# A change to a kernel

A Trainium2 kernel in raw Bass. Each change is traced through the code before it is run; then its result is given, and at the end why.

## The inputs

From the reference program:

~~~python
kernel_name = 'mk_decoder_postln_d2_seqx_r8_8a0f2f'
~~~

The reference program's inputs, by name, type and shape:

~~~text
x: float32 [16, 64, 256]
ctx_2048: float32 [16, 64, 256]
mask_BxS2_ik0: int32 [16, 64]
L0_attn_Wq: float32 [256, 256]
L0_attn_Wk: float32 [64, 256]
L0_attn_Wv: float32 [64, 256]
L0_attn_memory: float32 [64, 64]
L0_attn_memory_norm: float32 [64, 1]
L0_attn_memory_weight: float32 [1]
L0_xattn_Wq: float32 [64, 64]
L0_xattn_bq: float32 [64]
L0_xattn_Wk: float32 [64, 64]
L0_xattn_bk: float32 [64]
L0_xattn_Wv: float32 [64, 64]
L0_xattn_bv: float32 [64]
L0_xattn_Wo: float32 [64, 64]
L0_xattn_bo: float32 [64]
L0_ffn_rw1: float32 [256, 128]
L0_ffn_rw2: float32 [128, 8]
L0_ffn_w1: float32 [8, 256, 1024]
L0_ffn_b1: float32 [8, 1024]
L0_ffn_w2: float32 [8, 1024, 256]
L0_ffn_b2: float32 [8, 256]
L1_attn_Wq: float32 [256, 256]
L1_attn_Wk: float32 [256, 256]
L1_attn_Wv: float32 [256, 256]
L1_attn_Wo: float32 [256, 256]
L1_attn_Wb: float32 [256, 16]
L1_xattn_Wq: float32 [256, 256]
L1_xattn_bq: float32 [256]
L1_xattn_Wk: float32 [256, 256]
L1_xattn_bk: float32 [256]
L1_xattn_Wv: float32 [256, 256]
L1_xattn_bv: float32 [256]
L1_xattn_Wo: float32 [256, 256]
L1_xattn_bo: float32 [256]
L1_xattn_ln_gamma: float32 [256]
L1_xattn_ln_beta: float32 [256]
L1_xattn_residual_scale: float32 []
L1_ffn_gate_weight: float32 [64, 256]
L1_ffn_inv_mapping: int32 [8, 8]
L1_ffn_mask_up_W: float32 [8, 256, 8]
L1_ffn_gate_W: float32 [8, 176, 256]
L1_ffn_gate_qa: float32 [8, 8, 8, 256]
L1_ffn_gate_qb: float32 [8, 8, 176, 8]
L1_ffn_gate_scale: float32 [8, 176]
L1_ffn_up_W: float32 [8, 176, 256]
L1_ffn_up_qa: float32 [8, 8, 8, 256]
L1_ffn_up_qb: float32 [8, 8, 176, 8]
L1_ffn_up_scale: float32 [8, 176]
L1_ffn_down_W: float32 [8, 256, 176]
L1_ffn_down_qa: float32 [8, 8, 8, 176]
L1_ffn_down_qb: float32 [8, 8, 256, 8]
L1_ffn_down_scale: float32 [8, 256]
L1_ffn_sh_gate_W: float32 [352, 256]
L1_ffn_sh_up_W: float32 [352, 256]
L1_ffn_sh_down_W: float32 [256, 352]
~~~

## The kernel

This version passes the check below. Parts that the changes do not touch are left out, as marked.

~~~python
from contextlib import ExitStack
import numpy as np
import concourse.bass as bass
from concourse import mybir
F32 = mybir.dt.float32
F16 = mybir.dt.float16
BF16 = mybir.dt.bfloat16
I32 = mybir.dt.int32
ALU = mybir.AluOpType
ACT = mybir.ActivationFunctionType
AX = mybir.AxisListType
P = 128
B, S, D = 16, 64, 256
NT = B * S // P
KC = D // P
# ... lines 16 to 25 left out
CH, CHUNKS = 16, 4
# ... lines 27 to 31 left out
PACKS = {
    "consts": [("ident", P, (P,)), ("ones", P, (P,)), ("headmask0", P, (H0 // 2,)), ("headmask1", P, (8,)),
# ... lines 34 to 37 left out
               ("before", P, (P,)), ("full_tiles", P, (NT,)), ("tile_no", P, (ROW_TILES,))],
# ... lines 39 to 58 left out
    for name, rows, shape in parts:
# ... lines 60 to 67 left out
    def __init__(self, sem, base=0, before=None):
        self.sem, self.n, self.base, self.before = sem, base, base, before
    def by(self, instruction):
        instruction.then_inc(self.sem, 1)
        self.n += 1
        return self.n
# ... lines 74 to 93 left out
def wide(ap, axis, n):
    v = ap.unsqueeze(axis)
    shape = list(v.shape)
    shape[axis] = n
    return v.to_broadcast(shape)
def build(nc, a):
    ctx = ExitStack()
    with ctx:
# ... lines 102 to 104 left out
        def again(name, old, total):
            renamed.append((name, Signal(old.sem, total, old)))
            return renamed[-1][1]
        ARENA, BEYOND = 48000, 5200
        arena = Arena(ctx.enter_context(nc.sbuf_tensor("arena", [P, ARENA + BEYOND], F32)), ARENA)
        psum = ctx.enter_context(nc.psum_tensor("psum", [P, 8 * BANK], F32))
        def bank(i, n=1):
            return psum[:, i * BANK:(i + n) * BANK]
# ... lines 113 to 190 left out
        bx_ps, ptx_ready, pvx_done, onx_ready, otx_ps, otx_sb, ontx_ps, ontx_sb, yx_ps, yx_read = (
            signal(n) for n in ("bx_ps", "ptx_ready", "pvx_done", "onx_ready", "otx_ps", "otx_sb", "ontx_ps", "ontx_sb",
                                "yx_ps", "yx_read"))
# ... lines 194 to 200 left out
        both = arena.take(E0, NT + 2)
# ... lines 202 to 205 left out
        earlier = arena.take(E0, NT + 2)
# ... lines 207 to 252 left out
        r1_ps, r1_sb, lg_ps, p_exp, p_sub = (
            signal(n) for n in ("r1_ps", "r1_sb", "lg_ps", "p_exp", "p_sub"))
        marks_ready, cnt_ps, wc_ready, wct_ps, wct_sb = (
            signal(n) for n in ("marks_ready", "cnt_ps", "wc_ready", "wct_ps", "wct_sb"))
        b1_gelu, ce_ps, b1_spread, ceb_sb, const_read = (
            signal(n) for n in ("b1_gelu", "ce_ps", "b1_spread", "ceb_sb", "const_read"))
# ... lines 259 to 283 left out
        ti1, nd1 = arena.take(2, CH, CHUNKS * CH), arena.take(CH, CHUNKS * CH)
# ... lines 285 to 288 left out
        kbt1 = [arena.take(B, CHUNKS, 32), ctok.rearrange("p j d -> p (j d)").rearrange("p (b c i) -> p b c i", c=CHUNKS, i=32)]
# ... lines 290 to 305 left out
        na1 = arena.take(CHUNKS, B * KC, P)
        sq1 = kw1 = na1[:, CHUNKS - 1, B * KC - 4:, :].rearrange("p u x -> p (u x)").rearrange("p (a d) -> p a d", a=2)
        end1_at = arena.at
        arena.at = na1_at
        tst1, rm1 = arena.take(B * KC, CHUNKS * CH), arena.take(4, BANK)
# ... lines 311 to 322 left out
        flat_xt = xt.rearrange("p k n -> p (k n)")
        turns1 = [[kp1[:, e, k, 0:2 * D] for k in range(KC)] for e in range(2)]
# ... lines 325 to 331 stand in the diff
         ot1_sb, y1_ps, y1_read, blank1) = (signal(n) for n in (
             "pj1_ps", "pj1_sb", "ss_part", "ss_ready", "ss_std", "bz_exp", "turned1", "tr1_ps", "ft_sb",
# ... lines 334 to 344 left out
        na_dve = again("na_dve", otx_ps, B)
        nd1_ps = again("nd1_ps", r1_ps, 2)
        nd1_sb = again("nd1_sb", r1_sb, 2)
# ... lines 348 to 353 stand in the diff
        unit_pool = again("unit_pool", p_sub, 1)
        rest_ps = again("rest_ps", wct_ps, 1)
        rm1_ready = again("rm1_ready", wct_sb, 4)
        solve_ps = again("solve_ps", cnt_ps, 2)
        xv_act = again("xv_act", ce_ps, 1)
        raw_sb = again("raw_sb", ceb_sb, 1)
# ... lines 360 to 372 left out
        GROUPS, W_ORDER = 4, [*range(NT, 2 * NT), *range(NT)]
        UNITS = B * KC // GROUPS
        SOLVES = CHUNKS * GROUPS
        def invert1(engine, do, step, g):
            inv = ti1[:, g, :, :].rearrange("p j (c i) -> p j c i", c=CHUNKS)
# ... lines 378 to 388 stand in the diff
                                        op=ALU.add), ti1_ready[g] if j == CH - 2 else step)
        GROUP_ORDER = (2, 3, 0, 1)
        def group_units(t, q):
            return xv1.rearrange("p (s m q) x -> p s m q x", s=GROUPS, q=4)[:, GROUP_ORDER[t % GROUPS], :, q, :]
# ... lines 393 to 518 left out
        def _(sp):
# ... lines 520 to 535 left out
            sp.dma_start(a["rows"].rearrange("(j p) d -> p j d", p=P), x).then_inc(rows_out.sem, 16)
# ... lines 537 to 570 left out
            units = xv1.rearrange("p (j i k) x -> p j i (k x)", j=NT, i=2)
            for i in range(2):
                for n in range(CHUNKS):
                    at = S * i + CH * n
                    sp.dma_start(units[32 * n:32 * n + CH, :, i, :], vz1[at:at + CH, :, 0:D]).then_inc(xv1_in.sem, 16)
            for part, (first, end) in enumerate(((0, CH), (CH, KC * B - 4))):
                sp.wait_ge(na_act.sem, na_act.base + end // 2)
                sp.wait_ge(na_dve.sem, na_dve.base + end // 2)
                for chunk in range(1, CHUNKS):
                    rows = slice(32 * chunk, 32 * chunk + CH)
                    sp.dma_start(na1[rows, 0, first:end, :], na1[rows, chunk, first:end, :]).then_inc(gather_dma.sem, 16)
                sp.wait_ge(gather_dma.sem, gather_dma.base + 48 * (part + 1))
            for g in (1, 0):
                mine = a["inverse"][g * P:(g + 1) * P]
                sp.wait_ge(ti1_ready[g].sem, 1)
# ... lines 586 to 592 stand in the diff
            sp.dma_start(w_x1, a["w_xattn1"]).then_inc(loaded["w_xattn1"].sem, 16)
            sp.wait_ge(solve_ps.sem, solve_ps.base + SOLVES)
            sp.dma_start(k5.rearrange("p k n -> p (k n)"), a["kept"][0]).then_inc(k5_in.sem, 16)
# ... lines 596 to 636 left out
        def _(pool):
            def do(instruction, s=pool_step):
                pool.wait_ge(s.sem, s.by(instruction))
# ... lines 640 to 672 left out
            do(last, b1_spread)
# ... lines 674 to 705 left out
            pool.tensor_copy(ident1, c["ident"])
# ... lines 707 to 715 left out
            for m in range(CH):
                pool.memset(ti1.rearrange("p g j (c i) -> p g j c i", c=CHUNKS)[:, :, m, :, m], 1.0)
            do(pool.tensor_copy(spread1[0:32, :].rearrange("p (h i) -> p h i", i=CH), wide(c["ident"][0:32, 0:CH], 1, 8)))
            do(pool.tensor_copy(in_order1.rearrange("p (c i) -> p c i", i=CH),
# ... lines 720 to 738 stand in the diff
                do(pool.tensor_tensor(out=sm, in0=raw1(W_ORDER[n]).rearrange("p (h t) -> p h t", t=S),
                                      in1=wide(mx1[:, n % 2, :], 2, S), op=ALU.subtract), sm_pool)
            pool.wait_ge(rest_ps.sem, rest_ps.base + 2 * 3 * GROUPS)
# ... lines 742 to 745 left out
            pool.wait_ge(solve_ps.sem, solve_ps.base + SOLVES)
# ... lines 747 to 754 left out
            for i in range(4):
# ... lines 756 to 759 left out
                for r in range(2):
                    rows = slice(64 * r, 64 * r + 64)
# ... lines 762 to 772 left out
            for n in range(STEPS):
# ... lines 774 to 776 left out
                cols = slice(half * BANK, (half + 1) * BANK)
                for i, (kind, rows) in enumerate((("g", slice(0, P)), ("silu", slice(64, 64 + TAIL)))):
# ... lines 779 to 782 left out
        def _(pe):
            ident = c["ident"]
            def keep_clock(count, spare, eye=ident):
                for _ in range(count):
                    pe.matmul(bank(spare), eye, wide(eye, 1, BANK // P), start=True, stop=True)
            def turn_x(use, tiles=range(NT)):
                for j in tiles:
# ... lines 790 to 793 left out
                    for k in range(KC):
                        last = pe.transpose(bank(t % 2)[:, k * P:(k + 1) * P], x[:, j, k * P:(k + 1) * P], ident)
# ... lines 796 to 834 left out
            def replicate(u):
# ... lines 836 to 839 left out
                for g in range(2):
                    for i, w in enumerate((c["rep"], c["rep_turned"])):
                        for p in range(2):
                            rows = slice(64 * p, 64 * p + 64)
                            last = pe.matmul(replicated(u, p)[:, g * D:(g + 1) * D], w[rows, g, :], qr[rows, u % 2, i, :],
                                             start=(i == 0), stop=(i == 1), tile_position=(64 * p, 0), skip_group_check=True)
# ... lines 846 to 859 left out
            def scores0(b):
# ... lines 861 to 863 left out
                for pair in range(2):
                    for r in range(2):
                        for e in range(2):
                            rows = slice(64 * e + 32 * r, 64 * e + 32 * r + 32)
                            last = pe.matmul(bank(2 * (b % 2) + r)[64 * e:64 * e + 64, pair * D:(pair + 1) * D],
                                             q0[rows, pair, b * S:(b + 1) * S],
                                             kb0[rows, b, :, :].rearrange("p h t -> p (h t)"), start=True, stop=True,
                                             tile_position=(64 * e + 32 * r, 64 * e), skip_group_check=True)
                s0_ps.by(last)
            def memory0(j):
                if j >= 4 and j % 2 == 0:
                    pe.wait_ge(mem_read.sem, j - 2)
                for pair in range(2):
                    for e in range(2):
                        rows = slice(64 * e, 64 * e + 64)
                        at = (j % 2) * 130 + pair * 65
                        last = pe.matmul(bank(2 + 4 * (j // 2 % 2) + e)[:, at:at + 65], sig0[rows, pair, j * P:(j + 1) * P],
                                         a0["mem"][rows, :], start=True, stop=True, tile_position=(64 * e, 0),
                                         skip_group_check=True)
                mem_ps.by(last)
            def turn_scores0(b):
# ... lines 885 to 887 left out
                for r in range(2):
                    for pair in range(2):
                        for n in range(2):
                            at = (2 * r + pair) * D + n * P
                            to = (2 * r + n) * D + pair * P
                            last = pe.transpose(bank(4, 2)[:, to:to + P], sm0[:, b % 2, at:at + P], ident)
                t0_ps.by(last)
            def values0(b):
# ... lines 896 to 900 left out
                for q in range(4):
                    last = pe.matmul(bank(6)[32 * q:32 * q + 32, (b % 2) * D:(b % 2 + 1) * D], vb0[:, b, q, :],
                                     pt0[:, b % 2, q, :], start=True, stop=True, tile_position=(0, 32 * q),
                                     skip_group_check=True)
                o0_ps.by(last)
            def turn_out0(j):
# ... lines 907 to 909 left out
                for g in range(NQ):
                    last = pe.transpose(bank(7)[:, g * P:(g + 1) * P], ov0[:, j % 2, g, :], ident)
# ... lines 912 to 954 left out
            keep_clock(4, 3)
            def head_rows(h):
                return 32 * (h % 4), 32 * (h % 4) + 32, h // 4
            def first_scores_x(u, tc):
                b, h = divmod(u, HX)
# ... lines 960 to 974 left out
            def keys_by_queries(b, h, n, sc):
                r0, r1, g = head_rows(h)
                pe.matmul(bank(2 + 2 * (n % 2) + h % 2)[:, sc * D:(sc + 1) * D],
                          stack["k"][r0:r1, b, g, sc * P:(sc + 1) * P], stack["q"][r0:r1, b, g, :],
                          start=(sc == 0), stop=False, tile_position=(r0, 0), skip_group_check=True)
            def less_max(b, h, n):
                r0, _, _ = head_rows(h)
                return pe.matmul(bank(2 + 2 * (n % 2) + h % 2), selm[r0:r0 + 32, h, :],
                                 wide(nmtx[r0:r0 + 32, b % 2, :], 1, 2), start=False, stop=True,
                                 tile_position=(r0, 0), skip_group_check=True)
            def pair_x(n):
                b, p = divmod(n, PAIRS)
# ... lines 987 to 1015 left out
            def turn_out_x(b):
# ... lines 1017 to 1019 left out
                for tc in range(2):
                    last = pe.transpose(bank(7)[:, tc * P:(tc + 1) * P], otx[:, b % 2, tc * P:(tc + 1) * P], ident)
                otx_ps.by(last)
            def turn_back_x(b):
                pe.wait_ge(onx_ready.sem, b + 1)
                for tc in range(2):
                    last = pe.transpose(bank(7)[0:S, D + tc * P:D + (tc + 1) * P], onx[:, b % 2, tc, :], ident)
# ... lines 1027 to 1030 left out
            for u in range(NT, 2 * NT + 1):
                if u < 2 * NT:
                    project(u)
                if u == NT + 1:
                    keep_clock(1, 3)
                if u > NT:
                    replicate(u - 1)
            keep_clock(3, 3)
            pe.wait_ge(st_ready.sem, 4 * NT)
            pe.wait_ge(selm_ready.sem, 2)
            for u in range(2 * LEAD):
                for tc in range(2):
                    first_scores_x(u, tc)
                keep_clock(1, 5, ident16)
                if u == HX:
                    turn_max(0)
            for b in range(B + 1):
                for p in range(PAIRS):
# ... lines 1049 to 1056 left out
                    if b == B and p >= 1:
                        keep_clock(2, 5, ident16)
# ... lines 1059 to 1086 left out
            def turn_rows(r):
# ... lines 1088 to 1092 left out
                for k in range(KC):
                    last = pe.transpose(bank(6 + r % 2)[:, k * P:(k + 1) * P], xs[:, r % 2, k * P:(k + 1) * P], ident)
                xst_ps.by(last)
            def const_rows(half):
                pe.wait_ge(ceb_sb.sem, 1)
                pe.wait_ge(xst_sb.sem, xst_sb.base + 2 * half + 4)
                for q in range(4):
                    rows, b, at = slice(32 * q, 32 * q + 2 * E0), (2, 3, 6, 7)[q], (0, 0, D, D)[q]
# ... lines 1101 to 1103 left out
            def up(r):
                pe.wait_ge(w1_in[r % 2].sem, w1_in[r % 2].base + 32 * (r // 2 + 1))
                pe.wait_ge(xst_sb.sem, xst_sb.base + r + 1)
                for n in range(2):
                    if r >= 1:
                        pe.wait_ge(hid_ready.sem, hid_ready.base + 2 * (r - 1) + n + 1)
                    for i in range(4):
                        features = slice((4 * n + i) * P, (4 * n + i + 1) * P)
# ... lines 1112 to 1141 left out
            pe.wait_ge(b1_spread.sem, 1)
# ... lines 1143 to 1164 left out
            keep_clock(2, 7)
            pe.wait_ge(wc_ready.sem, 1)
            for i in range(2):
                for q in range(4):
                    last = pe.matmul(bank(0)[32 * q:32 * q + 2 * E0, i * P:(i + 1) * P], weight_c[:, 4 * i + q, :], ident,
# ... lines 1170 to 1235 left out
            def turn_heads1(j):
# ... lines 1237 to 1239 left out
                for half, parts in enumerate(((qk1[:, j, 0:D], kw1[:, j % 2, :]), (qk1[:, j, D:2 * D],))):
                    if j >= 1:
                        pe.wait_ge(ft_sb.sem, 2 * (j - 1) + half + 1)
                    for n, src in enumerate(parts):
                        for k in range(KC):
                            last = pe.transpose(bank(6 + half)[:, (2 * n + k) * P:(2 * n + k + 1) * P],
                                                src[:, k * P:(k + 1) * P], ident)
                    tr1_ps.by(last)
            def free_key_bank(n):
                if n < 6:
                    return
                m, r = divmod(n - 6, 4)
                if r < 2:
                    pe.wait_ge(na_act.sem, na_act.base + 2 * m + r + 1)
                else:
                    pe.wait_ge(na_dve.sem, na_dve.base + 2 * m + r - 1)
            def keys_by_keys(m):
# ... lines 1257 to 1259 left out
                for u in range(4):
                    b, k = 2 * m + u // 2, u % 2
                    at = slice(b * S, (b + 1) * S)
# ... lines 1263 to 1269 stand in the diff
                        if u == 3:
                            g1_ps.by(last)
# ... lines 1272 to 1280 stand in the diff
                if j < NT:
                    turn_heads1(j)
                if j >= 1:
# ... lines 1284 to 1301 stand in the diff
                    pe.matmul(bank(4 + 2 * (n % 2) + g), ident1, wide(causal1, 1, 8), start=True, stop=False,
                              skip_group_check=True)
                for i in range(2):
                    at = slice((2 * j + i) * S, (2 * j + i + 1) * S)
                    for k in range(KC):
                        for r in range(2):
                            to = ((i * KC + k) * 2 + r) * S
                            for quad in range(4):
                                g, e = divmod(quad, 2)
                                rows = slice(32 * quad, 32 * quad + 32)
                                last = pe.matmul(bank(4 + 2 * (n % 2) + g)[64 * e:64 * e + 64, to:to + S], qt1[rows, k, at],
                                                 kwp1[r][rows, k, at], start=False, stop=True,
                                                 tile_position=(32 * quad, 64 * e), skip_group_check=True)
                a1_ps.by(last)
            def turn_probs1(n):
# ... lines 1317 to 1319 left out
                for i in range(4):
                    last = pe.transpose(bank(6 + n % 2)[:, i * P:(i + 1) * P], sm1[:, n % 2, i * P:(i + 1) * P],
                                        ident)
                pt_ps.by(last)
# ... lines 1324 to 1334 stand in the diff
                    n = 2 * t + m
                    if n >= 4:
                        pe.wait_ge(rm1_ready.sem, rm1_ready.base + n - 3)
                    for q in range(4):
                        u = UNITS * group + 4 * m + q
                        lhs = na1[rows, chunk, u, :] if chunk else spread1
                        last = pe.matmul(bank(n % 4)[:, q * P:(q + 1) * P], lhs, xv1[rows, u, :], start=True, stop=True)
                    rest_ps.by(last)
            def solved_chunk(t):
                chunk, group = divmod(t, GROUPS)
                group = GROUP_ORDER[group]
# ... lines 1346 to 1352 stand in the diff
                        u = UNITS * group + 4 * m + q
                        last = pe.matmul(bank(4 + t % 2)[32 * q:32 * q + CH, m * P:(m + 1) * P],
                                         tst1[:, u, chunk * CH:(chunk + 1) * CH],
                                         rm1[:, (2 * t + m) % 4, q * P:(q + 1) * P], start=True, stop=True,
                                         tile_position=(0, 32 * q))
                solve_ps.by(last)
            pe.wait_ge(causal_ready.sem, causal_ready.base + 1)
            for n in range(NT):
# ... lines 1361 to 1377 stand in the diff
                    pe.wait_ge(vb1_sb.sem, b // 4 - 1)
                for r in range(2):
                    last = pe.matmul(bank(6 + b // 4 % 2)[64 * r:64 * r + 64, (b % 4) * P:(b % 4 + 1) * P],
                                     in_order1,
# ... lines 1382 to 1397 left out
            def turn_out1(j):
# ... lines 1399 to 1401 left out
                for k in range(KC):
                    last = pe.transpose(bank(2 + j % 2)[:, k * P:(k + 1) * P], on1[:, j % 2, k * P:(k + 1) * P],
                                        ident)
# ... lines 1405 to 1413 left out
            def scores5(j):
# ... lines 1415 to 1417 left out
                for i in range(2):
                    b = 2 * j + i
                    for k in range(KC):
                        for r in range(2):
                            for quad in range(4):
                                g, e = divmod(quad, 2)
                                rows, at = slice(32 * quad, 32 * quad + 32), ((i * KC + k) * 2 + r) * S
                                last = pe.matmul(bank(2 + 2 * (j % 2) + g)[64 * e:64 * e + 64, at:at + S],
                                                 kb5[rows, b, k, r, :], q5[rows, k, b * S:(b + 1) * S], start=True, stop=True,
                                                 tile_position=(32 * quad, 64 * e), skip_group_check=True)
# ... lines 1428 to 1438 left out
            def turn_out5(j):
# ... lines 1440 to 1442 left out
                for k in range(KC):
                    last = pe.transpose(bank(0)[:, k * P:(k + 1) * P], on5[:, j % 2, k * P:(k + 1) * P], ident)
# ... lines 1445 to 1479 left out
            for j in range(NT + 2):
# ... lines 1481 to 1486 left out
                if j == NT + 1:
                    keep_clock(3, 5)
# ... lines 1489 to 1500 left out
            def fuse_in(n):
# ... lines 1502 to 1505 left out
                cols = slice(half * BANK, (half + 1) * BANK)
                for k in range(KC):
                    bank_free(pe, (("x", k), n))
                for k in range(KC):
                    rows = slice(64 * k, 64 * k + 64)
# ... lines 1511 to 1541 left out
            def outputs(n):
# ... lines 1543 to 1546 left out
                for i in range(2):
                    for u in range(2):
                        cols = slice(u * D, (u + 1) * D)
# ... lines 1550 to 1553 left out
                for t in range(4):
                    pe.matmul(tile_sum(4 * half + t), h6[:, half, t * P:(t + 1) * P], e["dw"], start=False, stop=False,
                              skip_group_check=True)
                pe.wait_ge(mid_dve.sem, mid_dve.base + by_dve[key] + 1)
                for t in range(4):
                    out6_ps.by(pe.matmul(tile_sum(4 * half + t), ha6[:, half, t * P:(t + 1) * P], e["dwx"], start=False,
                                         stop=(n >= STEPS - 2), skip_group_check=True))
            pe.wait_ge(loaded["w_ffn1"].sem, 16)
            keep_clock(6, 5)
# ... lines 1563 to 1570 left out
            def shared_down(n, tiles):
                pe.wait_ge(sh_h.sem, sh_h.base + len(SHARED) * (n + 1))
                for t in tiles:
                    for c4, rows in enumerate(SHARED):
                        last = pe.matmul(tile_sum(4 * n + t), hs6[0:rows, c4, t * P:(t + 1) * P],
                                         f1["shd"][0:rows, c4, :], start=(t % 2 == 0 and c4 == 0), stop=False,
                                         skip_group_check=True)
# ... lines 1578 to 1581 left out
            for j in range(NT):
                last = pe.transpose(bank(6 + j // 4)[0:E1, (j % 4) * P:(j % 4 + 1) * P], prob6[:, j, :], ident)
# ... lines 1584 to 1595 left out
            for j in range(NT):
                last = pe.transpose(bank(6 + j // 4)[0:FX * KX + FX, (j % 4) * P:(j % 4 + 1) * P], mt6[:, j, :], ident)
# ... lines 1598 to 1616 left out
        def _(act):
            def do(instruction, s=act_step):
                act.wait_ge(s.sem, s.by(instruction))
            def copy_xt(use, tiles=range(NT)):
                for j in tiles:
                    t = (use - 1) * NT + j
                    act.wait_ge(xt_ps.sem, t + 1)
                    xt_sb.by(act.activation(xt[:, :, j * P:(j + 1) * P],
                                            bank(t % 2)[:, 0:D].rearrange("p (k n) -> p k n", k=KC), ACT.Copy))
            def ln_sqrt(part, lo=0, hi=NT):
                act.wait_ge(ln_var.sem, norm_no[part] + 1)
# ... lines 1628 to 1632 left out
            def table_of(function):
                do(act.activation(spare[:, 0:1], c["ident"][:, 0:1], function))
            def keep_project0(u):
                n, pair = PROJECT0[u]
                act.wait_ge(q_ps.sem, u + 1)
                at = slice(n * BANK, (n + 1) * BANK)
                q_sb.by(act.activation(kt0[:, at] if pair is None else q0[:, pair, at], bank(2 + u % 2), ACT.Copy))
            def hi_part(u):
                for p in range(2):
# ... lines 1642 to 1644 left out
                    hi_ready.by(act.activation(hi16[:, u % 2, p, :], replicated(u, p), ACT.Copy))
            def keep_v0(i):
# ... lines 1647 to 1651 left out
                for r in range(2):
                    rows = slice(64 * r, 64 * r + 64)
# ... lines 1654 to 1660 left out
            for u in range(NT + 1):
                if u < 4:
                    keep_project0(u + 2)
                if u >= 1:
# ... lines 1665 to 1671 stand in the diff
            vx_sb.by(act.activation(bo_x, bank(0)[:, 0:1], ACT.Identity, bias=x0["bo"]))
            act.wait_ge(pool_step.sem, 7)
            for n in range(NT):
# ... lines 1675 to 1678 left out
                vx_sb.by(act.activation(dst, src.rearrange("p a (x h c) -> p a x h c", h=2, c=DHX), ACT.Copy))
# ... lines 1680 to 1685 left out
            def keep_values0(b):
# ... lines 1687 to 1691 left out
                ov0_sb.by(act.activation(ov0[:, b // 2 % 2, :, (b % 2) * S:(b % 2 + 1) * S],
                                         bank(6)[:, (b % 2) * D:(b % 2 + 1) * D].rearrange("p (g s) -> p g s", g=NQ), ACT.Copy))
# ... lines 1694 to 1703 left out
            def copy_max(b):
# ... lines 1705 to 1707 left out
                nmtx_sb.by(act.activation(nmtx[:, b % 2, :], bank(6).bitcast(BF16)[:, 2 * D:3 * D], ACT.Copy))
            def copy_out(b):
# ... lines 1710 to 1712 left out
                otx_sb.by(act.activation(otx[:, b % 2, :], bank(6)[:, 0:D], ACT.Copy))
            def copy_back(b):
# ... lines 1715 to 1717 left out
                ontx_sb.by(act.activation(ontx[0:S, b % 2, :], bank(7)[0:S, D:2 * D], ACT.Copy))
# ... lines 1719 to 1750 left out
            for q in range(4):
                rows = slice(32 * q, 32 * q + 2 * E0)
                wct_sb.by(act.activation(wct[rows, 0:2 * P], bank(0)[rows, 0:2 * P], ACT.Copy))
# ... lines 1754 to 1769 left out
            def keep_v5(i):
                act.wait_ge(v5_ps.sem, i + 1)
                v5_sb.by(act.activation(v_kept[:, 4 * i:4 * i + 4, :].rearrange("p b x -> p (b x)"), bank(4 + i % 2), ACT.Copy))
# ... lines 1773 to 1785 left out
            for j in range(NT):
# ... lines 1787 to 1792 left out
                pj1_sb.by(act.activation(vz1[:, j, :], bank(3 + 2 * (j % 2))[:, 0:D + H1], ACT.Copy))
# ... lines 1794 to 1799 left out
            def keep_products(m):
                for r in range(2):
# ... lines 1802 to 1808 stand in the diff
                    act.activation(qt1[:, :, j * P:(j + 1) * P], bank(6)[:, 0:D].rearrange("p (k t) -> p k t", k=KC),
                                   ACT.Copy)
                    if j == 0:
                        act.wait_ge(pads_blank.sem, pads_blank.base + 2)
                    for k in range(KC):
                        last = act.activation(
                            kbt1[k][:, 2 * j:2 * j + 2, :, 0:CH].rearrange("p b c i -> p (b c) i"),
                            bank(6)[:, D + k * P:D + (k + 1) * P].rearrange("p (a i) -> p a i", i=CH), ACT.Copy)
# ... lines 1817 to 1823 left out
                if j >= 1:
                    keep_products(j - 1)
# ... lines 1826 to 1836 stand in the diff
                        last = act.activation(
                            kwp1[e][:, k, j * P:(j + 1) * P].rearrange("p (a i) -> p a i", i=CH),
# ... lines 1839 to 1841 left out
            act.wait_ge(xv1_in.sem, xv1_in.base + 16 * 2 * CHUNKS)
            for n in range(2 * NT):
                act.wait_ge(a1_ps.sem, n // 2 + 1)
                raw_sb.by(act.activation(raw1(W_ORDER[n]), bank(4 + 2 * (n // 2 % 2) + n % 2), ACT.Copy))
            def exp1(n):
                if n < POOL_FROM:
                    act.wait_ge(sm_ready.sem, n + 1)
                else:
                    act.wait_ge(sm_pool.sem, sm_pool.base + n - POOL_FROM + 1)
                sm_exp.by(act.activation(sm1[:, n % 2, :], sm1[:, n % 2, :], ACT.Exp, scale=float(DH1) ** -0.5))
            def keep_probs(n):
# ... lines 1853 to 1855 left out
                        act.wait_ge(ti1_out[g].sem, 16)
                pt_sb.by(act.activation(pt1[:, W_ORDER[n], :], bank(6 + n % 2), ACT.Copy))
# ... lines 1858 to 1864 stand in the diff
            for n in range(2):
                exp1(n)
            for t in range(SOLVES + 1):
                if t >= 1:
                    keep_solved(t - 1)
                if t < SOLVES:
# ... lines 1871 to 1874 left out
            for j in range(NT):
# ... lines 1876 to 1878 left out
                ot1_sb.by(act.activation(ot1[:, j % 2, :, :], bank(2 + j % 2)[:, 0:D]
                                         .rearrange("p (k t) -> p k t", k=KC), ACT.Copy))
# ... lines 1881 to 1894 left out
            def copy_out5(j):
# ... lines 1896 to 1898 left out
                ot5_sb.by(act.activation(ot5[:, j % 2, :, :], bank(0)[:, 0:D]
                                         .rearrange("p (k t) -> p k t", k=KC), ACT.Copy))
# ... lines 1901 to 1933 left out
            for i in range(2):
                act.wait_ge(wd6_ps.sem, wd6_ps.base + i + 1)
                wd6_sb.by(act.activation(wd6[0:E1, i * BANK:(i + 1) * BANK], bank(6 + i)[0:E1, :], ACT.Copy))
# ... lines 1937 to 1939 left out
            for i in range(2):
                act.wait_ge(wt6_ps.sem, wt6_ps.base + i + 1)
                wt6_sb.by(act.activation(wt6[0:FX * KX + FX, i * BANK:(i + 1) * BANK], bank(6 + i)[0:FX * KX + FX, :],
                                         ACT.Copy))
            shared_silu(1, parts6[1:])
            for n in range(STEPS):
                for i, (kind, src, dst) in enumerate((("g", slice(0, P), slice(0, P)),
                                                      ("t", slice(0, TAIL), slice(64, 64 + TAIL)))):
# ... lines 1948 to 1963 left out
        def _(dve):
            def do(instruction, s=dve_step):
                dve.wait_ge(s.sem, s.by(instruction))
# ... lines 1967 to 1979 left out
            def over_std(part, lo, hi):
                dve.wait_ge(ln_std.sem, norm_no[part] + 1)
# ... lines 1982 to 1989 left out
            def normalise(part, use):
                add_eps(0, NT)
                over_std(part, 0, NT)
# ... lines 1993 to 2048 left out
            dve.wait_ge(loaded["consts"].sem, 16)
            for u in range(NT + 1):
                if u < NT:
# ... lines 2052 to 2058 stand in the diff
            for m in range(2):
                memory_out0(m)
            softmax0(0)
# ... lines 2062 to 2077 left out
            def row_max(u):
                b, h = divmod(u, HX)
# ... lines 2080 to 2099 left out
            def add_x(b):
                j, half = b // 2, slice(64 * (b % 2), 64 * (b % 2) + 64)
# ... lines 2102 to 2108 left out
            do(dve.tensor_copy(ident16, c["ident"]), selm_ready)
# ... lines 2110 to 2179 left out
            for half in range(2):
                mine = slice(half * NT, (half + 1) * NT)
# ... lines 2182 to 2221 left out
            def add_const(half):
                dve.wait_ge(const_ps.sem, const_ps.base + half + 1)
                for i, at in enumerate((0, D)):
                    tiles = slice(4 * half + 2 * i, 4 * half + 2 * i + 2)
# ... lines 2226 to 2286 left out
            dve.wait_ge(v5_out.sem, 16)
            def keep_last_products(m):
# ... lines 2289 to 2295 stand in the diff
                    dve.wait_ge(tr1_ps.sem, 2 * (j - 1))
                key = qk1[:, j, D:2 * D].rearrange("p (h c) -> p h c", c=DH1)
# ... lines 2298 to 2304 left out
            dve.wait_ge(na_act.sem, na_act.base + 2 * NT)
            for chunk in (1, 3):
# ... lines 2307 to 2313 stand in the diff
                if n >= 2:
                    dve.wait_ge(pt_ps.sem, n - 1)
                sm = sm1[:, n % 2, :].rearrange("p (h t) -> p h t", t=S)
                scores = raw1(W_ORDER[n]).rearrange("p (h t) -> p h t", t=S)
                if n >= POOL_FROM:
                    if n >= POOL_FROM + 2:
                        dve.wait_ge(sm_pool.sem, sm_pool.base + n - POOL_FROM - 1)
# ... lines 2321 to 2325 left out
            def own_heads(t):
                for m in range(2):
                    n = 2 * t + m
                    dve.wait_ge(rest_ps.sem, rest_ps.base + n + 1)
                    if n >= 4:
                        dve.wait_ge(solve_ps.sem, solve_ps.base + n // 2 - 1)
                    do(dve.tensor_tensor(out=rm1[:, n % 4, :].rearrange("p (u h v) -> p u h v", u=4, h=8),
                                         in0=bank(n % 4).rearrange("p (u h v) -> p u h v", u=4, h=8),
# ... lines 2334 to 2343 stand in the diff
                src = bank(6 + i % 2).rearrange("p (q c) -> p q c", c=DH1)
                dst = vb1[:, 4 * i:4 * i + 4, :, :].rearrange("p b q (r c) -> p (b q) r c", r=2)
                dve.tensor_copy(dst[0:64, :, 0, 0:DH1], src[0:64, :, :])
# ... lines 2347 to 2384 left out
            for first in (32, 64):
                for at in range(first, 96, 32):
                    rows = slice(at, at + 32)
# ... lines 2388 to 2445 left out
            def shared_hidden(m):
                n, c4 = divmod(m, len(SHARED))
# ... lines 2448 to 2520 left out
            def hidden6(n, i):
                kind, src, rows = (("u", slice(0, P), P), ("t", slice(64, 64 + TAIL), TAIL))[i]
# ... lines 2523 to 2535 left out
            def down_ranks6(n):
                half = n % 2
                dve.wait_ge(mid_ps.sem, mid_ps.base + ring[("d", 0), n] + 1)
                for u in range(2):
                    cols, rows = slice(u * D, (u + 1) * D), slice(64 * u, 64 * u + 64)
# ... lines 2541 to 2575 left out
def constants():
# ... lines 2577 to 2579 left out
    k["ident"] = np.eye(P, dtype=n)
# ... lines 2581 to 2594 left out
    term = r % 32 // 8
    k["lo_q"] = -(term >= 2).astype(n)[:, None]
    k["lo_k"] = -(term % 2 == 1).astype(n)[:, None]
# ... lines 2598 to 2613 left out
def packed(parts, arrays):
    out = []
    for name, rows, shape in parts:
        part = np.asarray(arrays[name], dtype=np.float32).reshape(rows, -1)
        out.append(np.concatenate([part, np.zeros((P - rows, part.shape[1]), np.float32)]))
    return np.ascontiguousarray(np.concatenate(out, 1))
def chunks(w, rows=P):
# ... lines 2621 to 2706 left out
    for name, rows in (("rows", B * S), ("returned", 2 * B * S + ROW_TILES * P)):
# ... lines 2708 to 2713 left out
~~~

## The check

Each version is built for the chip and then run in the instruction-level simulator with its race detector on. The run must end, and the outputs must be finite and agree with the reference within bounds. A version can fail by a data race, a semaphore race, a deadlock, NaN or inf, wrong values, a read of memory that it has not written, or a refusal by the build. The simulator fills memory that was never written with NaN and refuses most reads of bytes that still belong to an earlier tile.

## Change 1, to the kernel above

~~~diff
--- before.py
+++ after.py
@@ -325,7 +325,7 @@
         sm1 = flat_xt[:, 0:4 * D].rearrange("p (a d) -> p a d", a=2)
         term1 = flat_xt[:, 4 * D:5 * D]
         in_order1 = flat_xt[:, 6 * D:6 * D + S]
-        POOL_FROM = 6
+        POOL_FROM = 2
         spread1 = std1.rearrange("p j h -> p (j h)")
         (pj1_ps, pj1_sb, ss_part, ss_ready, ss_std, bz_exp, turned1, tr1_ps, ft_sb, kb1_ready, a1_ps,
          sm_ready, sm_exp, pt_ps, pt_sb, vb1_ps, vb1_sb, o1_ps, on1_ready, ot1_ps,
@@ -348,6 +348,7 @@
         gather_dma = again("gather_dma", yx_ps, B)
         gather_last = again("gather_last", yx_read, B)
         parity_act = again("parity_act", p_exp, 1)
+        xv_dve = again("xv_dve", b1_spread, 1)
         mx_ready = again("mx_ready", lanes_ready, 2)
         sm_pool = again("sm_pool", marks_ready, 2)
         ti1_blank = again("ti1_blank", lg_ps, 1)
@@ -378,11 +379,15 @@
             if g == 0:
                 less = nd1.rearrange("p j (c i) -> p j c i", c=CHUNKS)
             else:
-                less = bank(0, 2).rearrange("p (i c j) -> p j c i", i=CH, c=CHUNKS)
-            terms = (term1, bank(2))[g]
+                less = bank(0, 4).rearrange("p (i w) -> p i w", i=CH)[:, :, 0:S]
+                less = less.rearrange("p i (c j) -> p j c i", c=CHUNKS)
+            spares = bank(0).rearrange("p (c w) -> p c w", c=CHUNKS)[:, :, S:2 * S]
             for j in range(CH - 1):
                 n = CH - 1 - j
-                term = terms[:, 0:(j + 1) * CHUNKS * n].rearrange("p (m c i) -> p m c i", c=CHUNKS, i=n)
+                if g == 0:
+                    term = term1[:, 0:(j + 1) * CHUNKS * n].rearrange("p (m c i) -> p m c i", c=CHUNKS, i=n)
+                else:
+                    term = spares[:, :, 0:(j + 1) * n].rearrange("p c (m i) -> p m c i", i=n)
                 do(engine.tensor_tensor(out=term, in0=wide(less[:, j, :, j + 1:CH], 1, j + 1),
                                         in1=wide(inv[:, 0:j + 1, :, j], 3, n), op=ALU.mult))
                 do(engine.tensor_tensor(out=inv[:, 0:j + 1, :, j + 1:CH], in0=inv[:, 0:j + 1, :, j + 1:CH], in1=term,
@@ -586,7 +591,7 @@
                 sp.dma_start(mine, ti1[:, g, :, :].rearrange("p j x -> p (j x)")).then_inc(ti1_out[g].sem, 16)
                 sp.wait_ge(ti1_out[g].sem, 16)
                 if g == 1:
-                    sp.wait_ge(nd1_ps.sem, nd1_ps.base + 4)
+                    sp.wait_ge(nd1_ps.sem, nd1_ps.base + 8)
                 sp.dma_start(tst1[:, g * CH:(g + 1) * CH, :], mine.rearrange("(u h) (j x) -> (h j) u x", h=8, j=CH))\
                   .then_inc(tst1_in[g].sem, 16)
             sp.wait_ge(a1_ps.sem, NT)
@@ -720,19 +725,21 @@
                                 c["ident"].rearrange("p (c w) -> p c w", c=CHUNKS)[:, :, 0:CH]), ti1_blank)
             for j in range(2, 4):
                 keys_by_parity(j)
-            pool.wait_ge(nd1_sb.sem, nd1_sb.base + 2)
+            pool.wait_ge(nd1_sb.sem, nd1_sb.base + 4)
             invert1(pool, do, pool_step, 0)
-            pool.wait_ge(nd1_ps.sem, nd1_ps.base + 4)
+            pool.wait_ge(nd1_ps.sem, nd1_ps.base + 8)
             for group in GROUP_ORDER:
                 units = slice(UNITS * group, UNITS * group + UNITS)
                 do(pool.tensor_copy(na1[32:64, 1, units, :].rearrange("p u (h i) -> p (u h) i", i=CH),
                                     wide(c["ident"][32:64, 32:32 + CH], 1, UNITS * 8)), unit_pool)
                 do(pool.memset(na1[64:96, 1, units, :], 0.0), unit_pool)
-            for chunk in (2, 3):
-                rows = slice(32 * chunk, 32 * chunk + 32)
-                do(pool.tensor_copy(na1[rows, chunk, :, :].rearrange("p u (h i) -> p (u h) i", i=CH),
-                                    wide(c["ident"][rows, 32 * chunk:32 * chunk + CH], 1, B * KC * 8)), unit_pool)
             for n in range(POOL_FROM, 2 * NT):
+                if n < POOL_FROM + 2 * GROUPS:
+                    chunk, group = divmod(n - POOL_FROM + 2 * GROUPS, GROUPS)
+                    rows = slice(32 * chunk, 32 * chunk + 32)
+                    units = slice(UNITS * GROUP_ORDER[group], UNITS * GROUP_ORDER[group] + UNITS)
+                    do(pool.tensor_copy(na1[rows, chunk, units, :].rearrange("p u (h i) -> p (u h) i", i=CH),
+                                        wide(c["ident"][rows, 32 * chunk:32 * chunk + CH], 1, UNITS * 8)), unit_pool)
                 pool.wait_ge(mx_ready.sem, mx_ready.base + n - POOL_FROM + 1)
                 pool.wait_ge(pt_ps.sem, n - 1)
                 sm = sm1[:, n % 2, :].rearrange("p (h t) -> p h t", t=S)
@@ -1263,7 +1270,7 @@
                     for r in range(4):
                         rows = slice(32 * r, 32 * r + 32)
                         last = pe.matmul(
-                            bank((4 * m + r) % 6).rearrange("p (c u e i) -> p c u e i", c=CHUNKS, u=4, e=2)[:, :, u, :, :],
+                            bank((4 * m + r + 2) % 6).rearrange("p (c u e i) -> p c u e i", c=CHUNKS, u=4, e=2)[:, :, u, :, :],
                             kbt1[k][rows, b, :, :].rearrange("p c i -> p (c i)"),
                             kp1[rows, :, k, at].rearrange("p e (c i) -> p c e i", i=CH),
                             start=True, stop=True, tile_position=(32 * r, 0), skip_group_check=True)
@@ -1272,9 +1279,9 @@
             def turn_diagonal(g, banks):
                 rows = na1[:, 0, :, :].rearrange("p u (h i) -> p (u h) i", i=CH)
                 for i in range(CH):
-                    last = pe.matmul(bank(banks[i // 8])[:, i % 8 * S:(i % 8 + 1) * S], rows[:, g * P:(g + 1) * P, i],
-                                     in_order1, start=True, stop=True, skip_group_check=True)
-                    if i % 8 == 7:
+                    last = pe.matmul(bank(banks[i // 4])[:, i % 4 * P:(i % 4 + 1) * P], rows[:, g * P:(g + 1) * P, i],
+                                     wide(in_order1, 1, 2), start=True, stop=True, skip_group_check=True)
+                    if i % 4 == 3:
                         nd1_ps.by(last)
             keep_clock(8, 0)
             for j in range(NT + 1):
@@ -1284,18 +1291,18 @@
                     keys_by_keys(j - 1)
             pe.wait_ge(gather_dma.sem, gather_dma.base + 48)
             pe.wait_ge(ti1_blank.sem, ti1_blank.base + 1)
-            turn_diagonal(0, (6, 7))
+            turn_diagonal(0, range(4, 8))
             pe.wait_ge(gather_dma.sem, gather_dma.base + 96)
             pe.wait_ge(gather_last.sem, gather_last.base + 3)
-            turn_diagonal(1, range(2))
+            turn_diagonal(1, range(4))
             def scores1(n):
                 j = W_ORDER[2 * n] // 2
                 if j < 4:
                     pe.wait_ge(kb1_ready.sem, j + 1)
                 else:
                     pe.wait_ge(parity_act.sem, parity_act.base + j - 3)
-                if n == 1:
-                    pe.wait_ge(nd1_sb.sem, nd1_sb.base + 2)
+                if n < 2:
+                    pe.wait_ge(nd1_sb.sem, nd1_sb.base + 2 * n + 2)
                 if n >= 2:
                     pe.wait_ge(raw_sb.sem, raw_sb.base + 2 * (n - 2) + 2)
                 for g in range(2):
@@ -1324,11 +1331,12 @@
             def rest_of_chunk(t):
                 chunk, group = divmod(t, GROUPS)
                 if chunk:
-                    pe.wait_ge(xv_act.sem, xv_act.base + 4 * (t - GROUPS) + 4)
+                    pe.wait_ge(xv_act.sem, xv_act.base + 3 * (t - GROUPS) + 3)
+                    pe.wait_ge(xv_dve.sem, xv_dve.base + t - GROUPS + 1)
                     if chunk == 1:
                         pe.wait_ge(unit_pool.sem, unit_pool.base + 2 * group + 2)
                     else:
-                        pe.wait_ge(unit_pool.sem, unit_pool.base + 2 * GROUPS + chunk - 1)
+                        pe.wait_ge(unit_pool.sem, unit_pool.base + GROUPS * chunk + group + 1)
                 rows = slice(0, (P, 96, 96, P)[chunk])
                 group = GROUP_ORDER[group]
                 for m in range(2):
@@ -1346,7 +1354,8 @@
                 if t in (0, GROUPS // 2):
                     pe.wait_ge(tst1_in[group // 2].sem, 16)
                 if t >= 2:
-                    pe.wait_ge(xv_act.sem, xv_act.base + 4 * (t - 2) + 4)
+                    pe.wait_ge(xv_act.sem, xv_act.base + 3 * (t - 2) + 3)
+                    pe.wait_ge(xv_dve.sem, xv_dve.base + t - 1)
                 for m in range(2):
                     pe.wait_ge(rm1_ready.sem, rm1_ready.base + 2 * t + m + 1)
                     for q in range(4):
@@ -1361,17 +1370,20 @@
                 scores1(n)
             pe.wait_ge(ti1_ready[1].sem, 1)
             pe.wait_ge(xv1_in.sem, xv1_in.base + 16 * 2 * CHUNKS)
-            pe.wait_ge(raw_sb.sem, raw_sb.base + 2 * NT)
             for t in range(SOLVES + 1):
                 if t < SOLVES:
                     rest_of_chunk(t)
+                if t == 0:
+                    pe.wait_ge(raw_sb.sem, raw_sb.base + 2 * NT)
                 if t == 1:
                     keep_clock(2, 5)
                 if t >= 1:
                     solved_chunk(t - 1)
                 if t < SOLVES:
                     turn_probs1(t)
-            pe.wait_ge(xv_act.sem, xv_act.base + 4 * SOLVES)
+            keep_clock(2, 2)
+            pe.wait_ge(xv_act.sem, xv_act.base + 3 * SOLVES)
+            pe.wait_ge(xv_dve.sem, xv_dve.base + SOLVES)
             pe.wait_ge(pt_sb.sem, 2 * NT)
             for b in range(B):
                 if b >= 8 and b % 4 == 0:
@@ -1665,7 +1677,7 @@
                     hi_part(u - 1)
                 if 5 <= u < 7:
                     keep_v0(u - 5)
-                if u == 7:
+                if u == 5:
                     act.wait_ge(q_sb.sem, 6)
                     elu_exp.by(act.activation(sig0, q0, ACT.Exp))
             act.wait_ge(vx_ps.sem, 1)
@@ -1802,7 +1814,7 @@
                     act.wait_ge(g1_ps.sem, g1_ps.base + 4 * m + r + 1)
                     na_act.by(act.activation(
                         na1[:, :, 4 * m:4 * m + 4, 32 * r:32 * r + 32],
-                        bank((4 * m + r) % 6).rearrange("p (c u x) -> p c u x", c=CHUNKS, u=4), ACT.Copy))
+                        bank((4 * m + r + 2) % 6).rearrange("p (c u x) -> p c u x", c=CHUNKS, u=4), ACT.Copy))
             for j in range(NT + 1):
                 if j < NT:
                     act.wait_ge(tr1_ps.sem, 2 * j + 1)
@@ -1826,11 +1838,12 @@
             act.wait_ge(na_act.sem, na_act.base + 2 * NT)
             act.wait_ge(na_dve.sem, na_dve.base + 2 * NT)
             gather_last.by(act.activation(na1[64:96, 0, B * KC - 4:, :], na1[64:96, 2, B * KC - 4:, :], ACT.Copy))
-            for half in range(2):
-                act.wait_ge(nd1_ps.sem, nd1_ps.base + half + 1)
+            for part in range(4):
+                act.wait_ge(nd1_ps.sem, nd1_ps.base + part + 1)
                 nd1_sb.by(act.activation(
-                    nd1.rearrange("p j (c i) -> p i c j", c=CHUNKS)[:, 8 * half:8 * half + 8, :, :],
-                    bank(6 + half).rearrange("p (i c j) -> p i c j", i=8, c=CHUNKS), ACT.Copy))
+                    nd1.rearrange("p j (c i) -> p i c j", c=CHUNKS)[:, 4 * part:4 * part + 4, :, :],
+                    bank(4 + part).rearrange("p (i w) -> p i w", i=4)[:, :, 0:S].rearrange("p i (c j) -> p i c j", c=CHUNKS),
+                    ACT.Copy))
             for j in range(4, NT):
                 for k in range(KC):
                     for e in range(2):
@@ -1858,7 +1871,7 @@
             def keep_solved(t):
                 chunk = t // GROUPS
                 act.wait_ge(solve_ps.sem, solve_ps.base + t + 1)
-                for q in range(4):
+                for q in range(3):
                     xv_act.by(act.activation(group_units(t, q)[32 * chunk:32 * chunk + CH],
                                              bank(4 + t % 2)[32 * q:32 * q + CH, 0:D].rearrange("p (m x) -> p m x", m=2),
                                              ACT.Copy))
@@ -2052,7 +2065,7 @@
                     rope_x(u)
                 if u >= 1:
                     stack_x(u - 1)
-                if u == 7:
+                if u == 6:
                     dve.wait_ge(elu_exp.sem, 1)
                     do(dve.tensor_scalar(sig0, sig0, 1.0, -1.0, ALU.min, ALU.add))
                     do(dve.tensor_tensor(out=sig0, in0=q0, in1=sig0, op=ALU.max), elu_ready)
@@ -2289,7 +2302,7 @@
                 for r in (2, 3):
                     dve.wait_ge(g1_ps.sem, g1_ps.base + 4 * m + r + 1)
                     na_dve.by(dve.tensor_copy(na1[:, :, 4 * m:4 * m + 4, 32 * r:32 * r + 32],
-                                              bank((4 * m + r) % 6).rearrange("p (c u x) -> p c u x", c=CHUNKS, u=4)))
+                                              bank((4 * m + r + 2) % 6).rearrange("p (c u x) -> p c u x", c=CHUNKS, u=4)))
                 dve.wait_ge(na_dve.sem, na_dve.n)
             for j in range(NT):
                 if j >= 2:
@@ -2307,7 +2320,7 @@
                 rows = slice(32 * chunk, 32 * chunk + 32)
                 do(dve.tensor_copy(na1[rows, 0, B * KC - 4:, :], na1[rows, chunk, B * KC - 4:, :]), gather_last)
             dve.wait_ge(ti1_blank.sem, ti1_blank.base + 1)
-            dve.wait_ge(nd1_ps.sem, nd1_ps.base + 4)
+            dve.wait_ge(nd1_ps.sem, nd1_ps.base + 8)
             invert1(dve, do, dve_step, 1)
             def softmax1(n):
                 dve.wait_ge(raw_sb.sem, raw_sb.base + n + 1)
@@ -2334,10 +2347,17 @@
                                          in1=wide(wide(c["headmask1"], 2, DH1), 1, 4), op=ALU.mult), rm1_ready)
             for n in range(2):
                 softmax1(n)
+            def keep_last_solved(t):
+                dve.wait_ge(solve_ps.sem, solve_ps.base + t + 1)
+                xv_dve.by(dve.tensor_copy(group_units(t, 3)[32 * (t // GROUPS):32 * (t // GROUPS) + CH],
+                                          bank(4 + t % 2)[96:96 + CH, 0:D].rearrange("p (m x) -> p m x", m=2)))
             for t in range(SOLVES):
                 own_heads(t)
+                if t >= 1:
+                    keep_last_solved(t - 1)
                 if t + 2 < 2 * NT:
                     softmax1(t + 2)
+            keep_last_solved(SOLVES - 1)
             for i in range(4):
                 dve.wait_ge(vb1_ps.sem, i + 1)
                 dve.wait_ge(blank1.sem, 3)
~~~

### Trace

1. Hunks in order.
- `POOL_FROM` 6 to 2.
- `xv_dve` added on the semaphore of `b1_spread`, base 1.
- `invert1`: for g=1, `less` spans banks 0-3 at pitch 128, and the terms go in the spare columns of bank 0.
- SP waits for `nd1_ps` 8.
- Pool: `nd1_sb` 4, `nd1_ps` 8; the chunk 2 and 3 identity copies are split by group inside the softmax loop.
- `keys_by_keys` banks become `(4 * m + r + 2) % 6`, likewise in the ACT and DVE readers.
- `turn_diagonal`: four rows per bank, each doubled; banks 4-7 for g=0, 0-3 for g=1.
- `scores1` waits per n.
- `xv_act` counts 3 per solve, `xv_dve` 1.
- The `raw_sb` wait moves after `rest_of_chunk(0)`; `keep_clock(2, 2)` added.
- The ELU steps move earlier.
- ACT copies nd1 in four parts; `keep_solved` takes three quadrants and DVE takes the fourth.

2. `xv_dve`: old total 1 comes from `do(last, b1_spread)`, and PE waits for that 1 before the later phase. DVE increments 16 times (t=0..15), reaching base+16, which is what `xv_dve.base + SOLVES` asks. The count agrees.

3. `invert1` for g=1: `less` has 16 rows of 128 columns, 2048 fp32, four banks. The spares are columns 64..127 of each of four slots in bank 0. A term needs (j+1)(15-j) columns per chunk: 15 at j=0, 64 at j=7, 15 at j=14, so 64 just fits and never meets `less` in columns 0..63. The multiply has one PSUM input (`less`) and one SBUF input (`inv`); the add has SBUF `inv` and PSUM `term`. VectorE may take one tensor from PSUM, so both are legal. Pool runs g=0 only, with `nd1` and `term1` in SBUF.

4. `turn_diagonal`: 16 rows, four to a bank, give four increments a call, hence 4 then 8. `wide(in_order1, 1, 2)` supplies 128 columns, matching the output. ACT reads `bank(4 + part)` after part+1; g=1 accounts for 5..8. The waits for 4 and 8 fit.

5. Do the rotated key banks stay free of each other? With n = 4m+r the bank is (n+2)%6, still repeating after six, and `free_key_bank(n)` waits for the reader of n-6. First trip m=0: banks 2,3,4,5. m=3 (n=12..15): 2,3,4,5. m=7 (n=28..31): 0,1,2,3. Within this loop each reuse has its wait.

6. What do banks 4 and 5 hold when the loop ends? n=26 is (28%6)=4 and n=27 is (29%6)=5: m=6, r=2 and 3. Their reader is DVE: `for r in (2, 3)` in `keep_last_products(6)`, whose copies make `na_dve` base+13 and base+14.

7. Which `na_dve` values has PE required by then? `free_key_bank` goes to n=31. n=28 and 29 give divmod 5,2 and 5,3, so `na_dve` base+11 and base+12. n=30 and 31 give 6,0 and 6,1, which are `na_act` waits. The highest is base+12, short of 13 and 14.

8. Does the gather close it? PE next waits for `gather_dma.base + 48`. SP issues those DMAs after `na_act.base + end // 2` and `na_dve.base + end // 2` with end=CH=16: base+8, meaning m=0..3. The base+14 wait belongs to SP's second part (end=28), reflected only in `gather_dma.base + 96`, which PE awaits after `turn_diagonal(0, range(4, 8))`. So 48 does not close it.

9. Does `ti1_blank` close it? It is incremented by Pool after copies of identity constants into `in_order1`. No printed Pool line before it waits for `na_dve`; lines 707 to 715 and the start of `keys_by_keys` (1257-1259) are left out. The m=6 products follow `turn_heads1(7)`, so a DVE signal needed for that transpose cannot cover their reading. ACT finishing m=6 says nothing of DVE.

10. So PE may write bank 4, i=0..3, and bank 5, i=4..7, while DVE still copies n=26 or 27 out of them, in the same quadrants. The Trainium skill's PSUM page says a TensorE write and a VectorE read in one bank and quadrant raise `PSUM_COLLISION`, with no arbitration. The old call used banks 6 and 7, outside the key banks. For g=1 there is no such hole: `gather_last` 3 follows both complete `na` counts.

11. `scores1`: n=0 writes banks 4,5 after `nd1_sb` 2, n=1 banks 6,7 after 4. These match the ACT parts.

12. Solve loop: PE trip t issues rest(t), solved(t-1), probs(t). DVE trip t runs `own_heads(t)`, then waits `solve_ps` t, which PE supplies in its own trip t. `solved_chunk(t)` needs `xv_dve` t-1, given by `keep_last_solved(t-2)`. At t=4 rest needs `xv_dve` 1, given in DVE trip 1. No cycle. ACT reads partitions 0..79 and DVE 96..111 of the same bank, different quadrants.

13. The moved `raw_sb` wait: `rest_of_chunk(0)` writes banks 0 and 1, freed by `ti1_ready[1]`; the first writes to banks 4 and 6 follow the wait. `keep_clock(2, 2)` follows `rm1_ready` 32, so bank 2 has been read. The `unit_pool` order is 8 increments, then 4 for chunk 2 and 4 for chunk 3; chunk 3, group 3 waits for 16. That agrees.

14. ELU: `keep_project0` makes six `q_sb` by u=3, so the wait at u=5 is met; DVE at u=6 waits for `elu_exp`.

15. The solve pipeline and inversion close. What remains is banks 4 and 5 at the first `turn_diagonal`, with PE holding only `na_dve` base+12 against a needed base+14. Unless an omitted Pool or PE wait covers it, the forecast is an unordered PSUM read and write, met before any later phase.

Verdict before the run: it fails with a data race (chance of passing: 33 in 100).

### Result

The version failed with a data race.

~~~text
PsumBankConflict: PSUM bank conflict (core 0): PE WRITE(psum) and the earlier DVE READ(psum) both use PSUM bank 4, partitions 0-31, and nothing orders them: the earlier instruction is DVE instruction #582 and engine PE is only synchronized with DVE instructions through #581.
Prior Instruction I-11629 : DVE TensorCopy wait:S[ontx_ps]>=43 out=[dt.float32@arena_set+31982:[[53200, 128], [4096, 4], [128, 4], [1, 32]]] in=[dt.float32@psum_set+2048:[[4096, 128], [1, 512]]]  update:S[otx_ps]++1
Current Instruction I-6384 :  PE Matmult wait:S[lg_ps]>=2 out=[dt.float32@psum_set+2048:[[4096, 128], [1, 128]]] in=[dt.float32@arena_set+3584:[[53200, 128], [0, 2], [1, 64]], dt.float32@arena_set+28846:[[53200, 128], [16, 128]]] start_tensor_calc=True stop_tensor_calc=True tile_size=(128, 128) tile_position=(0, 0) 
~~~

## Trying a fix

Step 10 found this. Bank 4 is n=26: DVE #582 waits for `ontx_ps` 43, which is base 16 plus 27, and makes `na_dve` base+13. PE, holding only base+12 (#581), writes there after `lg_ps` 2. Base+14 also covers bank 5.

~~~diff
--- before.py
+++ after.py
@@ -1292,4 +1292,5 @@
             pe.wait_ge(gather_dma.sem, gather_dma.base + 48)
             pe.wait_ge(ti1_blank.sem, ti1_blank.base + 1)
+            pe.wait_ge(na_dve.sem, na_dve.base + 2 * NT - 2)
             turn_diagonal(0, range(4, 8))
             pe.wait_ge(gather_dma.sem, gather_dma.base + 96)
~~~

Base+14 orders both DVE copies, n=26 and n=27, before PE writes banks 4 and 5. Both depend only on key products that PE issued earlier, so no cycle appears, and the later two increments follow the counted ones. The call for g=1 is covered by `gather_last` 3. The remaining risk is a later fault hidden so far, in the inversion's spare columns, the split softmax or the shared solve copies; their printed counts agree. Chance of passing: 82 in 100.

The patched version passed the check.

The run confirms that a wait for `na_dve` base+14 removes the conflict and that no later fault shows in the simulator; the patched version was not run on a chip. The patch cures the fault. The only order it adds beyond the need is that the matmuls into bank 4 also wait for the n=27 copy out of bank 5; the matmuls into banks 6 and 7 follow those into bank 5 in PE's program order anyway. The try's "base+12 (#581)" joins two facts that no printed line joins: which signal reaches #581 is not shown.

## Why change 1 failed

The deciding rule is from the Trainium skill's PSUM page: a TensorE write and a VectorE read in one bank and quadrant at the same time collide without arbitration, and the read mostly returns wrong data. The copy would be at risk on a chip whenever the write overlaps it, and wrong where the write lands before it; not run there. Before the change, `turn_diagonal(0, (6, 7))` used banks outside the rotation.

The trace in hindsight. The forecast was right. Steps 6 to 8 decided it and hold when recounted. Step 9 rested on left-out Pool lines and the unseen start of `keys_by_keys`; the result settles that nothing there orders bank 4's copy. Step 14's "six `q_sb` by u=3" relies on two earlier projections that are not printed. The patched version keeps the rest of the change, so steps 3, 11, 12 and 13, which closed the inversion, scores and solve pipeline, agree with its pass in the simulator. The trace named no second fault beyond bank 5, the n=27 half of the same one.

To carry over. When a change moves a writer onto PSUM banks that a rotation still uses, find the last product in each bank and the engine that reads it, and check that the new writer's waits, directly or through another engine, cover that read; a gather's partial count may stop short.
